# A change to a kernel

A Trainium2 kernel in Tile for eight cores. Each change is traced through the code before it is run; then its result is given, and at the end why.

## The inputs

From the reference program:

~~~python
kernel_name = 'mk_prb_d1_jaxref_r8_21286a'
~~~

The reference program's inputs, by name, type and shape, before any split over the cores:

~~~text
L0_attn_x: bfloat16 [4, 1024, 128]
L0_attn_Wqkv: bfloat16 [128, 384]
L0_attn_Wproj: bfloat16 [128, 128]
L0_ffn_Wg: bfloat16 [128, 512]
L0_ffn_bg: bfloat16 [512]
L0_ffn_Wu: bfloat16 [128, 512]
L0_ffn_bu: bfloat16 [512]
L0_ffn_Wd: bfloat16 [512, 128]
L0_ffn_bd: bfloat16 [128]
L0_ffn_Wq: bfloat16 [128, 512]
L0_ffn_keys: bfloat16 [4, 64, 2, 64]
L0_ffn_down_embed: bfloat16 [512, 128]
L0_ffn_up_embed: bfloat16 [512, 128]
~~~

## The kernel

This version passes the check below.

~~~python
DEBUG=True
import numpy as np
import ml_dtypes
import concourse.bass as bass
import concourse.tile as tile
from concourse import mybir
BF = mybir.dt.bfloat16
F32 = mybir.dt.float32
I32 = mybir.dt.int32
ALU = mybir.AluOpType
ACTF = mybir.ActivationFunctionType
AX = mybir.AxisListType
ET = mybir.EngineType
NH, DH, C = 16, 8, 128
T = 1024
NKT = 8
SCALE = 1.0 / float(np.sqrt(8.0))
LIMIT = 75.0 * float(np.sqrt(8.0))
def input_shard_spec():
    return {"L0_attn_x": (("core_a", "core_b"), None, None)}
def _tables():
    bf = ml_dtypes.bfloat16
    hm = (np.arange(128)[:, None] // DH == np.arange(NH)[None, :]).astype(np.float32)
    hm8 = (np.arange(128)[:, None] % 64 // DH == np.arange(8)[None, :]).astype(np.float32)
    con = np.concatenate([np.eye(128, dtype=np.float32), hm, hm8], axis=1)
    inv = 1.0 / 10000.0 ** (np.arange(0, DH, 2, dtype=np.float32) / DH)
    fr = np.arange(T, dtype=np.float32)[None, :] * inv[:, None]
    cos = np.tile(np.repeat(np.cos(fr), 2, axis=0), (NH, 1))
    sin = np.tile(np.repeat(np.sin(fr), 2, axis=0), (NH, 1))
    rope = np.stack([cos, sin], axis=1)
    par = np.repeat(np.array([[0.0], [1.0]], np.float32), NH, axis=1)
    return con.astype(bf), rope.astype(bf), par.astype(bf)
def kernel(tc: tile.TileContext, ins: dict, outs: list) -> None:
    nc = tc.nc
    out = outs[0]
    con_np, rope_np, par_np = _tables()
    con_d = nc.inline_tensor(con_np, name="c_con")
    rope_d = nc.inline_tensor(rope_np, name="c_rope")
    par_d = nc.inline_tensor(par_np, name="c_par")
    eng = {ET.PE, ET.Activation, ET.DVE, ET.Pool, ET.SP}
    with (
        tc.sbuf_pool(name="const", bufs=1) as cp,
        tc.sbuf_pool(name="work", bufs=2) as wp,
        tc.sbuf_pool(name="pp", bufs=8) as ppool,
        tc.psum_pool(name="sc", bufs=2) as scp,
        tc.psum_pool(name="ya", bufs=2) as yap,
        tc.psum_pool(name="ms", bufs=2) as msp,
        tc.manual_schedule(engines=eng),
    ):
        x_sb = cp.tile([128, NKT, C], BF, name="x_sb")
        xv = ins["L0_attn_x"][0].rearrange("(p kt) c -> p kt c", kt=NKT)
        nc.sync.dma_start(out=x_sb[:, 0:4, :], in_=xv[:, 0:4, :])
        nc.scalar.dma_start(out=x_sb[:, 4:8, :], in_=xv[:, 4:8, :])
        con = cp.tile([128, 136 + NH], BF, name="con")
        nc.sync.dma_start(out=con[:], in_=con_d[:])
        ident = con[:, 0:128]
        hm = con[:, 128 : 128 + NH]
        hm8 = con[:, 128 + NH : 136 + NH]
        wqkv = cp.tile([128, 384], BF, name="wqkv")
        nc.sync.dma_start(out=wqkv[:], in_=ins["L0_attn_Wqkv"][:, :])
        down = cp.tile([128, 4, 128], BF, name="down")
        nc.sync.dma_start(out=down[:], in_=ins["L0_ffn_down_embed"].rearrange("(p a) d -> p a d", a=4))
        wq = cp.tile([128, 512], BF, name="wq")
        nc.sync.dma_start(out=wq[:], in_=ins["L0_ffn_Wq"][:, :])
        rope = cp.tile([128, 2, T], BF, name="rope")
        nc.sync.dma_start(out=rope[:], in_=rope_d[:])
        keys = cp.tile([128, 2, 128], BF, name="keys")
        nc.sync.dma_start(out=keys[:], in_=ins["L0_ffn_keys"].rearrange("h k p n -> (h k) (p n)").rearrange("(a r) f -> r a f", a=2))
        wg = cp.tile([128, 512], BF, name="wg")
        nc.sync.dma_start(out=wg[:], in_=ins["L0_ffn_Wg"][:, :])
        bgu = cp.tile([128, 8], BF, name="bgu")
        nc.sync.dma_start(out=bgu[:, 0:4], in_=ins["L0_ffn_bg"].rearrange("(p a) -> p a", a=4))
        nc.sync.dma_start(out=bgu[:, 4:8], in_=ins["L0_ffn_bu"].rearrange("(p a) -> p a", a=4))
        wu = cp.tile([128, 512], BF, name="wu")
        nc.sync.dma_start(out=wu[:], in_=ins["L0_ffn_Wu"][:, :])
        wd = cp.tile([128, 4, 128], BF, name="wd")
        nc.sync.dma_start(out=wd[:], in_=ins["L0_ffn_Wd"].rearrange("(p a) d -> p a d", a=4))
        up = cp.tile([128, 4, 128], BF, name="up")
        nc.sync.dma_start(out=up[:], in_=ins["L0_ffn_up_embed"].rearrange("(p a) d -> p a d", a=4))
        par_sp = nc.sync.partition_id() % 2
        par_act = nc.scalar.partition_id() % 2
        par_dve = nc.vector.partition_id() % 2
        parow = cp.tile([1, NH], BF, name="parow")
        nc.sync.dma_start(out=parow[:], in_=par_d[bass.ds(par_sp, 1)])
        xo = cp.tile([128, 4, C], BF, name="xo")
        xov = ins["L0_attn_x"][0].rearrange("(g p two) c -> two p g c", two=2, p=128)
        nc.sync.dma_start(out=xo[:], in_=xov[bass.ds(par_sp, 1)].rearrange("o p g c -> (o p) g c"))
        wproj = cp.tile([128, 128], BF, name="wproj")
        nc.sync.dma_start(out=wproj[:], in_=ins["L0_attn_Wproj"][:, :])
        bd = cp.tile([128, 128], BF, name="bd")
        nc.sync.dma_start(out=bd[:], in_=ins["L0_ffn_bd"][:].unsqueeze(0).to_broadcast([128, 128]))
        wz = cp.tile([128, 512], BF, name="wz")
        nc.gpsimd.memset(wz[:], 0.0)
        eps = cp.tile([128, 1], F32, name="eps")
        nc.gpsimd.memset(eps[:], 1e-5)
        xnT = cp.tile([128, T + 8], BF, name="xnT")
        nc.gpsimd.memset(xnT[:, 0:1], 0.0)
        vaug = cp.tile([128, NKT, NH, 9], BF, name="vaug")
        nc.gpsimd.memset(vaug[:, :, :, 8:9], 1.0)
        pz = [cp.tile([128, NH, 128], BF, name=f"pz{i}") for i in range(2)]
        wrot = cp.tile([128, 256], BF, name="wrot")
        hmx = cp.tile([128, 8, 128], BF, name="hmx")
        dact = cp.tile([128, 1], F32, name="dact")
        nc.scalar.activation(out=dact[:], in_=eps[:], func=ACTF.Sqrt)
        dummy = scp.tile([128, 512], F32, name="dummy", tag="sc")
        def heat(n):
            for _ in range(n):
                nc.tensor.matmul(dummy[:], lhsT=wz[:, 0:128], rhs=wz[:], start=True, stop=True)
        st = cp.tile([128, NKT, 6], F32, name="st")
        mv = cp.tile([128, NKT, 2], F32, name="mv")
        sd = cp.tile([128, NKT], F32, name="sd")
        rstd = cp.tile([128, NKT], F32, name="rstd")
        nmr = cp.tile([128, NKT], F32, name="nmr")
        xn = cp.tile([128, NKT, C], BF, name="xn")
        downT = cp.tile([128, 4, 128], BF, name="downT")
        wqT = cp.tile([128, 4, 128], BF, name="wqT")
        keysT = cp.tile([128, 256], BF, name="keysT")
        wqs = cp.tile([128, 4, 128], BF, name="wqs")
        wqk = cp.tile([128, 512], BF, name="wqk")
        bcol = cp.tile([128, 8], F32, name="bcol")
        def bst(kt):
            nc.vector.bn_stats(out=st[:, kt, :], in_=x_sb[:, kt, :])
        def bag(kt):
            nc.vector.bn_aggr(out=mv[:, kt, :], in_=st[:, kt, :])
        def sq(hf):
            ks = slice(hf * 4, hf * 4 + 4)
            nc.scalar.activation(out=sd[:, ks], in_=mv[:, ks, 1], func=ACTF.Sqrt, bias=eps[:])
        def rcp(hf):
            ks = slice(hf * 4, hf * 4 + 4)
            nc.vector.reciprocal(out=rstd[:, ks], in_=sd[:, ks])
        def norm(kt, e):
            e.tensor_scalar(out=xn[:, kt, :], in0=x_sb[:, kt, :], scalar1=mv[:, kt, 0:1], scalar2=rstd[:, kt : kt + 1], op0=ALU.subtract, op1=ALU.mult)
        def norm_act(kt):
            nc.scalar.activation(out=xn[:, kt, :], in_=x_sb[:, kt, :], func=ACTF.Identity, scale=rstd[:, kt : kt + 1], bias=nmr[:, kt : kt + 1])
        heat(6)
        wv2 = wqkv[:, 0:256].rearrange("p (i two) -> p i two", two=2)
        wr2 = wrot[:].rearrange("p (i two) -> p i two", two=2)
        nc.gpsimd.tensor_scalar(out=wr2[:, :, 0], in0=wv2[:, :, 1], scalar1=-1.0, scalar2=None, op0=ALU.mult)
        nc.gpsimd.tensor_copy(out=wr2[:, :, 1], in_=wv2[:, :, 0])
        for kt in range(4):
            bst(kt)
        for kt in range(4):
            bag(kt)
        sq(0)
        bst(4)
        bst(5)
        rcp(0)
        bst(6)
        nc.vector.scalar_tensor_tensor(out=nmr[:, 0:1], in0=mv[:, 0, 0:1], scalar=-1.0, in1=rstd[:, 0:1], op0=ALU.mult, op1=ALU.mult)
        bst(7)
        for kt in range(4, 8):
            bag(kt)
        norm(3, nc.gpsimd)
        pd = msp.tile([128, 4, 128], BF, name="pd", tag="ms")
        for c in range(4):
            nc.tensor.transpose(out=pd[:, c, :], in_=down[:, c, :], identity=ident)
        nc.scalar.copy(out=downT[:], in_=pd[:])
        norm_act(0)
        sq(1)
        nc.scalar.activation(out=dact[:], in_=eps[:], func=ACTF.Silu)
        norm(1, nc.vector)
        norm(2, nc.vector)
        rcp(1)
        norm(7, nc.gpsimd)
        norm(4, nc.vector)
        norm(5, nc.vector)
        norm(6, nc.vector)
        nc.gpsimd.tensor_copy(out=wqs[:].rearrange("d h (p n) -> d p h n", p=2), in_=wq[:].rearrange("d (p h n) -> d p h n", p=2, h=4))
        heat(3)
        pts = [yap.tile([128, 4, 128], BF, name="pt", tag="ya") for _ in range(2)]
        for kt in (0, 1, 2, 3):
            nc.tensor.transpose(out=pts[0][:, kt, :], in_=xn[:, kt, :], identity=ident)
        heat(1)
        for kt in (4, 5, 6, 7):
            nc.tensor.transpose(out=pts[1][:, kt % 4, :], in_=xn[:, kt, :], identity=ident)
        pk = msp.tile([128, 2, 128], BF, name="pk", tag="ms")
        for a in range(2):
            nc.tensor.transpose(out=pk[:, a, :], in_=keys[:, a, :], identity=ident)
        pw = scp.tile([128, 4, 128], BF, name="pw", tag="sc")
        for h in range(4):
            nc.tensor.transpose(out=pw[:, h, :], in_=wqs[:, h, :], identity=ident)
        heat(3)
        for hf, pr_ in enumerate((par_dve, par_act)):
            ov_ = xnT[:, bass.ds(hf * 4 + 1 - pr_, 1024)].rearrange("c (p k) -> c k p", k=8)[:, 0:4, :]
            if hf == 0:
                nc.vector.tensor_copy(out=ov_, in_=pts[0][:])
            else:
                nc.scalar.copy(out=ov_, in_=pts[1][:])
        nc.vector.tensor_copy(out=wqT[:], in_=pw[:])
        nc.scalar.copy(out=keysT[:], in_=pk[:].rearrange("p a b -> p (a b)"))
        xoT = xnT[:, 0:T].rearrange("c (i two) -> c i two", two=2)[:, :, 1]
        nc.gpsimd.tensor_copy(out=bcol[:], in_=bgu[:])
        nc.gpsimd.tensor_copy(out=hmx[:], in_=hm8.unsqueeze(2).to_broadcast([128, 8, 128]))
        nc.gpsimd.tensor_copy(out=vaug[0:1, 0, :, 8], in_=parow[:])
        for z_ in pz:
            nc.gpsimd.memset(z_[:, :, 0:64], 0.0)
        act = cp.tile([128, 4, 512], BF, name="act")
        se = cp.tile([128, 4, 512], BF, name="se")
        rq = rope[:].rearrange("c s (i two) -> c s i two", two=2)
        q1 = wp.tile([128, 512], BF, name="q1")
        q2 = wp.tile([128, 512], BF, name="q2")
        qr = cp.tile([128, 512], BF, name="qr")
        k1 = wp.tile([128, 1024], BF, name="k1")
        k2 = wp.tile([128, 1024], BF, name="k2")
        kT = cp.tile([128, T], BF, name="kT")
        qz = cp.tile([128, 8, 512], BF, name="qz")
        wg4 = wg[:].rearrange("d (m a) -> d a m", a=4)
        wu4 = wu[:].rearrange("d (m a) -> d a m", a=4)
        sgs = {}
        pus = {}
        def do_ht(c):
            ph = msp.tile([128, 512], F32, name="ph", tag="ms")
            nc.tensor.matmul(ph[:], lhsT=downT[:, c, :], rhs=xoT, start=True, stop=True)
            nc.scalar.activation(out=se[:, c, :], in_=ph[:], func=ACTF.Silu)
        def do_g(c):
            pg = msp.tile([128, 512], F32, name="pg", tag="ms")
            nc.tensor.matmul(pg[:], lhsT=wg4[:, c, :], rhs=xoT, start=True, stop=True)
            sg = cp.tile([128, 512], BF, name=f"sg{c}")
            nc.scalar.activation(out=sg[:], in_=pg[:], func=ACTF.Silu, bias=bcol[:, c : c + 1])
            sgs[c] = sg
        def u_mm(c):
            pus[c] = msp.tile([128, 512], F32, name="pu", tag="ms")
            nc.tensor.matmul(pus[c][:], lhsT=wu4[:, c, :], rhs=xoT, start=True, stop=True)
        def u_ev(c):
            nc.vector.scalar_tensor_tensor(out=act[:, c, :], in0=pus[c][:], scalar=bcol[:, 4 + c : 5 + c], in1=sgs[c][:], op0=ALU.add, op1=ALU.mult)
        def do_qz(g, e):
            s = slice(g * 128, g * 128 + 128)
            e.tensor_tensor(out=qz[:, :, s], in0=qr[:, s].unsqueeze(1).to_broadcast([128, 8, 128]), in1=hmx[:], op=ALU.mult)
        def k_mm(hf, ka, kb):
            s = slice(hf * 512, hf * 512 + 512)
            nc.tensor.matmul(ka, lhsT=wqkv[:, 128:256], rhs=xnT[:, s], start=True, stop=True)
            nc.tensor.matmul(kb, lhsT=wrot[:, 128:256], rhs=xnT[:, s], start=True, stop=True)
        def k_rope(hf, ka, kb):
            s = slice(hf * 512, hf * 512 + 512)
            nc.vector.tensor_tensor(out=k1[:, s], in0=ka, in1=rope[:, 0, s], op=ALU.mult)
            nc.vector.tensor_tensor(out=k2[:, s], in0=kb, in1=rope[:, 1, s], op=ALU.mult)
            nc.vector.tensor_tensor(out=kT[:, s], in0=k1[:, s], in1=k2[:, s], op=ALU.add)
        def v_mm(hf, pv):
            for j in range(4):
                kt = hf * 4 + j
                nc.tensor.matmul(pv[:, j, :, :].rearrange("p h d -> p (h d)"), lhsT=xnT[:, kt * 128 : kt * 128 + 128], rhs=wqkv[:, 256:384], start=True, stop=True)
        def v_ev(hf, pv):
            nc.vector.tensor_copy(out=vaug[:, hf * 4 : hf * 4 + 4, :, 0:8], in_=pv[:])
        xb = cp.tile([128, 4, C], F32, name="xb")
        def do_xb():
            nc.gpsimd.tensor_tensor(out=xb[:], in0=xo[:], in1=bd[:].unsqueeze(1).to_broadcast([128, 4, 128]), op=ALU.add)
        ffn = cp.tile([128, 4, C], F32, name="ffn")
        S = [dict() for _ in range(4)]
        def xo_g(g):
            return xnT[:, g * 256 : g * 256 + 256].rearrange("c (i two) -> c i two", two=2)[:, :, 1]
        def e0(g):
            d = S[g]
            sim = msp.tile([128, 8, 64], F32, name="sim", tag="ms")
            nc.tensor.matmul(sim[:].rearrange("p a b -> p (a b)"), lhsT=xo_g(g), rhs=wqk[:], start=True, stop=True)
            d["sim"] = sim
        def e0v(g):
            d = S[g]
            sim = d["sim"]
            mx = cp.tile([128, 8, 8], F32, name=f"mx{g}")
            for i in range(8):
                nc.vector.max(out=mx[:, i, :], in_=sim[:, i, :])
            cen = cp.tile([128, 352], F32, name=f"cen{g}")
            mxb = mx[:, :, 0:1]
            nc.vector.tensor_tensor(out=cen[:, 0:256].rearrange("p (h k) -> p h k", h=4), in0=sim[:, 4:8, :], in1=mxb[:, 4:8].to_broadcast([128, 4, 64]), op=ALU.subtract)
            nc.vector.tensor_tensor(out=cen[:, 256:288].rearrange("p (h k) -> p h k", h=4), in0=sim[:, 0:4, 0:8], in1=mxb[:, 0:4].to_broadcast([128, 4, 8]), op=ALU.subtract)
            nc.vector.tensor_tensor(out=cen[:, 288:352].rearrange("p (h k) -> p h k", h=8), in0=mx[:], in1=mxb.to_broadcast([128, 8, 8]), op=ALU.subtract)
            d["cen"] = cen
        def e1(g):
            d = S[g]
            ex = cp.tile([128, 352], F32, name=f"ex{g}")
            nc.scalar.activation(out=ex[:], in_=d["cen"][:], func=ACTF.Exp)
            d["ey"] = ex[:, 0:256].rearrange("p (h k) -> p h k", h=4)
            d["e8"] = ex[:, 256:288].rearrange("p (h k) -> p h k", h=4)
            d["et"] = ex[:, 288:352].rearrange("p (h k) -> p h k", h=8)
        def e2a(g):
            d = S[g]
            pr = cp.tile([128, 4, 8, 8], F32, name=f"pr{g}")
            nc.gpsimd.tensor_tensor(out=pr[:], in0=d["et"][:, 0:4, :].unsqueeze(3).to_broadcast([128, 4, 8, 8]), in1=d["et"][:, 4:8, :].unsqueeze(2).to_broadcast([128, 4, 8, 8]), op=ALU.mult)
            d["pr"] = pr
        def e2b(g):
            d = S[g]
            p8 = cp.tile([128, 4, 8], F32, name=f"p8{g}")
            for h in range(4):
                nc.vector.max(out=p8[:, h, :], in_=d["pr"][:, h, :, :].rearrange("p a b -> p (a b)"))
            d["p8"] = p8
        def e2c(g):
            d = S[g]
            z = cp.tile([128, 4], F32, name=f"z{g}")
            nc.vector.tensor_reduce(out=z[:], in_=d["p8"][:], axis=AX.X, op=ALU.add)
            d["z"] = z
        def e2d(g):
            d = S[g]
            rz = cp.tile([128, 4], F32, name=f"rz{g}")
            nc.vector.reciprocal(out=rz[:], in_=d["z"][:])
            d["rz"] = rz
        def e2e(g):
            d = S[g]
            exn = cp.tile([128, 4, 8], F32, name=f"exn{g}")
            nc.gpsimd.tensor_tensor(out=exn[:], in0=d["e8"], in1=d["rz"][:].unsqueeze(2).to_broadcast([128, 4, 8]), op=ALU.mult)
            d["exn"] = exn
            d["E"] = cp.tile([128, 4, 8, 64], F32, name=f"E{g}")
            d["W"] = cp.tile([128, 4, 512], BF, name=f"W{g}")
            d["ws"] = cp.tile([128, 4], F32, name=f"ws{g}")
        def e2t(g):
            d = S[g]
            thr = cp.tile([128, 4], F32, name=f"thr{g}")
            nc.vector.scalar_tensor_tensor(out=thr[:], in0=d["p8"][:, :, 7], scalar=1.0 - 2.0**-20, in1=d["rz"][:], op0=ALU.mult, op1=ALU.mult)
            d["thr"] = thr
        def e3(g, h):
            d = S[g]
            nc.gpsimd.tensor_tensor(out=d["E"][:, h], in0=d["ey"][:, h, :].unsqueeze(1).to_broadcast([128, 8, 64]), in1=d["exn"][:, h, :].unsqueeze(2).to_broadcast([128, 8, 64]), op=ALU.mult)
        def e4(g, h):
            d = S[g]
            e2_ = d["E"][:, h].rearrange("p a b -> p (a b)")
            nc.vector.scalar_tensor_tensor(out=d["W"][:, h, :], in0=e2_, scalar=d["thr"][:, h : h + 1], in1=e2_, op0=ALU.is_ge, op1=ALU.mult, accum_out=d["ws"][:, h : h + 1])
        def e4r(g):
            d = S[g]
            wt = cp.tile([128, 4], F32, name=f"wt{g}")
            nc.gpsimd.tensor_scalar(out=wt[:], in0=d["ws"][:], scalar1=-1.0, scalar2=1.0, op0=ALU.mult, op1=ALU.add)
            nc.gpsimd.tensor_tensor(out=d["W"][:, :, 511], in0=d["W"][:, :, 511], in1=wt[:], op=ALU.add)
        def e5(g):
            d = S[g]
            W4 = d["W"][:].rearrange("p h (m a) -> p h a m", a=4)
            gT = [msp.tile([128, 4, 64], F32, name="gT", tag="ms") for _ in range(2)]
            for c in range(4):
                for h in range(4):
                    for r in range(2):
                        rs_ = slice(r * 64, r * 64 + 64)
                        nc.tensor.matmul(gT[r][:, c, :], lhsT=W4[rs_, h, c, :], rhs=con[rs_, r * 64 : r * 64 + 64], start=(h == 0), stop=(h == 3))
            d["gT"] = gT
        def e5a(g):
            d = S[g]
            A = cp.tile([128, 4, 128], BF, name=f"A{g}")
            for r in range(2):
                o = g * 128 + r * 64
                nc.vector.tensor_tensor(out=A[:, :, r * 64 : r * 64 + 64], in0=d["gT"][r][:], in1=se[:, :, o : o + 64], op=ALU.mult)
            d["A"] = A
        def e6(g):
            d = S[g]
            tsl = slice(g * 128, g * 128 + 128)
            po = msp.tile([128, 128], F32, name="po", tag="ms")
            for c in range(4):
                nc.tensor.matmul(po[:], lhsT=act[:, c, tsl], rhs=wd[:, c, :], start=(c == 0), stop=False)
            for c in range(4):
                nc.tensor.matmul(po[:], lhsT=d["A"][:, c, :], rhs=up[:, c, :], start=False, stop=(c == 3))
            d["po"] = po
        def e6a(g):
            nc.vector.tensor_tensor(out=ffn[:, g, :], in0=S[g]["po"][:], in1=xb[:, g, :], op=ALU.add)
        ysl = cp.tile([128, 4, NH, DH], BF, name="ysl")
        flag = cp.tile([128, 1], I32, name="flag")
        G = {}
        def gd_pool():
            nc.gpsimd.memset(ysl[:], 0.0)
        def gd0():
            mqk = cp.tile([128, 2], F32, name="mqk")
            nc.vector.tensor_reduce(out=mqk[:, 0:1], in_=qr[:], axis=AX.X, op=ALU.max, apply_absolute_value=True)
            G["mqk"] = mqk
        def gd1():
            nc.vector.tensor_reduce(out=G["mqk"][:, 1:2], in_=kT[:], axis=AX.X, op=ALU.max, apply_absolute_value=True)
        def gd2a():
            bnd = cp.tile([128, 128], BF, name="bnd")
            nc.vector.tensor_tensor(out=bnd[:], in0=G["mqk"][:, 0:1].to_broadcast([128, 128]), in1=G["mqk"][:, 1:2].to_broadcast([128, 128]), op=ALU.mult)
            G["bnd"] = bnd
        def gd2b():
            G["pbn"] = msp.tile([128, NH], F32, name="pbn", tag="ms")
            nc.tensor.matmul(G["pbn"][:], lhsT=G["bnd"][:], rhs=hm, start=True, stop=True)
        def gd2c():
            bmx = cp.tile([128, 1], F32, name="bmx")
            nc.vector.tensor_reduce(out=bmx[:], in_=G["pbn"][:], axis=AX.X, op=ALU.max)
            nc.vector.tensor_scalar(out=flag[:], in0=bmx[:], scalar1=LIMIT, scalar2=None, op0=ALU.is_gt)
        def gd_if():
            rv = nc.values_load(flag[0:1, 0:1], engines=[ET.PE, ET.Activation, ET.DVE, ET.Pool, ET.SP], min_val=0, max_val=1)
            with tc.If(rv > 0):
                cm = cp.tile([128, 256], BF, name="cm")
                nc.gpsimd.memset(cm[:], 0.0)
                nc.gpsimd.affine_select(out=cm[:], in_=cm[:], pattern=[[-1, 256]], compare_op=ALU.is_ge, fill=-1e30, base=1, channel_multiplier=2)
                pad = cp.tile([1, NH], BF, name="pad")
                nc.gpsimd.tensor_scalar(out=pad[:], in0=parow[:], scalar1=1e30, scalar2=-1e30, op0=ALU.mult, op1=ALU.add)
                on1 = cp.tile([1, 128], BF, name="on1")
                nc.gpsimd.memset(on1[:], 1.0)
                with tc.For_i(0, NH, 1) as h:
                    qh = wp.tile([128, 4, 128], BF, name="qh")
                    nc.vector.tensor_tensor(out=qh[:], in0=qr[:].rearrange("c (g q) -> c g q", g=4), in1=con[:, bass.ds(h + 128, 1)].unsqueeze(2).to_broadcast([128, 4, 128]), op=ALU.mult)
                    for g in range(4):
                        n = 256 * (g + 1)
                        halves = [(a, min(512, n - a)) for a in range(0, n, 512)]
                        rm = wp.tile([128, 2], F32, name="rm")
                        sls = []
                        for i, (a, w) in enumerate(halves):
                            sl = msp.tile([128, 512], F32, name="sl", tag="ms")
                            last = a + w == n
                            nc.tensor.matmul(sl[:, 0:w], lhsT=qh[:, g, :], rhs=kT[:, a : a + w], start=True, stop=False, skip_group_check=True)
                            if last:
                                nc.tensor.matmul(sl[:, w - 256 : w], lhsT=ident, rhs=cm[:], start=False, stop=(a > 0), skip_group_check=True)
                            if a == 0:
                                nc.tensor.matmul(sl[:, 0:1], lhsT=on1[:], rhs=pad[:, 0:1], start=False, stop=True, skip_group_check=True)
                            nc.vector.tensor_reduce(out=rm[:, i : i + 1], in_=sl[:, 0:w], axis=AX.X, op=ALU.max)
                            sls.append(sl)
                        nm = wp.tile([128, 1], F32, name="nm")
                        nc.vector.tensor_reduce(out=nm[:], in_=rm[:, 0 : len(halves)], axis=AX.X, op=ALU.max)
                        nc.vector.tensor_scalar(out=nm[:], in0=nm[:], scalar1=-SCALE, scalar2=None, op0=ALU.mult)
                        pe = wp.tile([128, 1024], BF, name="pe")
                        for sl, (a, w) in zip(sls, halves):
                            nc.scalar.activation(out=pe[:, a : a + w], in_=sl[:, 0:w], func=ACTF.Exp, scale=SCALE, bias=nm[:])
                        pT = msp.tile([128, 8, 128], BF, name="pT", tag="ms")
                        for kt in range(2 * g + 2):
                            nc.tensor.transpose(out=pT[:, kt, :], in_=pe[:, kt * 128 : kt * 128 + 128], identity=ident)
                        pS = wp.tile([128, 8, 128], BF, name="pS")
                        nc.scalar.copy(out=pS[:, 0 : 2 * g + 2, :], in_=pT[:, 0 : 2 * g + 2, :])
                        py = msp.tile([128, 9], F32, name="py", tag="ms")
                        for kt in range(2 * g + 2):
                            nc.tensor.matmul(py[:], lhsT=pS[:, kt, :], rhs=vaug[:, kt, bass.ds(h, 1), :].rearrange("p o e -> p (o e)"), start=(kt == 0), stop=(kt == 2 * g + 1))
                        ry = wp.tile([128, 1], F32, name="ry")
                        nc.vector.reciprocal(out=ry[:], in_=py[:, 8:9])
                        nc.vector.tensor_scalar(out=ysl[:, g, bass.ds(h, 1), :].rearrange("p o e -> p (o e)"), in0=py[:, 0:8], scalar1=ry[:], scalar2=None, op0=ALU.mult)
        chunks = []
        for g in range(4):
            for kt in [2 * g, 2 * g + 1] + list(range(2 * g)):
                if kt == 2 * g + 1:
                    chunks.append((g, kt, 0, 16, 64))
                else:
                    chunks.append((g, kt, 0, 8, 0))
                    chunks.append((g, kt, 8, 16, 0))
        NCH = len(chunks)
        first_of = {}
        last_of = {}
        for n, ch in enumerate(chunks):
            first_of.setdefault(ch[0], n)
            last_of[ch[0]] = n
        scs, Ps, yas = {}, {}, {}
        def score(n):
            g, kt, lo, hi, q0 = chunks[n]
            w = 128 - q0
            nm = (hi - lo) // 2
            m0 = lo // 2
            sc = scp.tile([128, 2, nm, w], F32, name="sc", tag="sc")
            for r in range(2):
                rs_ = slice(r * 64, r * 64 + 64)
                nc.tensor.matmul(sc[:, r], lhsT=kT[rs_, kt * 128 : kt * 128 + 128], rhs=qz[rs_, m0 : m0 + nm, g * 128 + q0 : g * 128 + 128], start=True, stop=True)
            scs[n] = sc
        def expo(n):
            g, kt, lo, hi, q0 = chunks[n]
            if q0 == 0:
                P = ppool.tile([128, 8, 128], BF, name="P")
            else:
                P = pz[g % 2]
            nc.scalar.activation(out=P[:, :, q0:], in_=scs.pop(n)[:].rearrange("p r m q -> p (r m) q"), func=ACTF.Exp, scale=SCALE)
            Ps[n] = P
        def mask(n):
            g, kt, lo, hi, q0 = chunks[n]
            pm = Ps[n][:, :, q0 : q0 + 64]
            nc.gpsimd.affine_select(out=pm, in_=pm, pattern=[[0, hi - lo], [2, 64]], compare_op=ALU.is_ge, fill=0.0, base=1, channel_multiplier=-1)
        done = {}
        def pvm(n, part):
            g, kt, lo, hi, q0 = chunks[n]
            k = done.get(g, 0)
            done[g] = k + 1
            if k == 0:
                yas[g] = [yap.tile([128, NH, 9], F32, name="ya", tag="ya") for _ in range(2)]
            ya = yas[g]
            P = Ps[n]
            nm = (hi - lo) // 2
            js = list(range(hi - lo))
            js = js[part * len(js) // 2 : (part + 1) * len(js) // 2]
            for j in js:
                h = 8 * (j // nm) + lo // 2 + j % nm
                for r in range(2):
                    rs_ = slice(r * 64, r * 64 + 64)
                    nc.tensor.matmul(ya[r][:, h, :], lhsT=P[rs_, j, :], rhs=vaug[rs_, kt, h, :], start=(k == 0 and j == js[0]), stop=(k == npv[g] - 1), skip_group_check=True)
        tl = {}
        def t0a(g):
            ys = cp.tile([128, NH, 9], F32, name=f"ys{g}")
            nc.vector.tensor_copy(out=ys[:], in_=yas[g][0][:])
            tl[g] = ys
        def t0b(g):
            ys = tl[g]
            nc.vector.tensor_tensor(out=ys[:], in0=yas[g][1][:], in1=ys[:], op=ALU.add)
        def t0c(g):
            rs = cp.tile([128, NH], F32, name=f"rs{g}")
            nc.vector.reciprocal(out=rs[:], in_=tl[g][:, :, 8])
            tl[g] = (tl[g], rs)
        def t0d(g):
            ys, rs = tl[g]
            yn = cp.tile([128, NH, DH], BF, name=f"yn{g}")
            nc.vector.tensor_tensor(out=yn[:], in0=ys[:, :, 0:8], in1=rs[:].unsqueeze(2).to_broadcast([128, NH, DH]), op=ALU.mult)
            tl[g] = yn[:].rearrange("p h d -> p (h d)")
        def t1a(g):
            nc.vector.copy_predicated(out=tl[g], mask=flag[:].to_broadcast([128, 128]), data=ysl[:, g].rearrange("p h d -> p (h d)"))
        def t1b(g):
            pyT = msp.tile([128, 128], BF, name="pyT", tag="ms")
            nc.tensor.transpose(out=pyT[:], in_=tl[g], identity=ident)
            tl[g] = pyT
        def t1c(g):
            yT = cp.tile([128, 128], BF, name=f"yT{g}")
            nc.vector.tensor_copy(out=yT[:], in_=tl[g][:])
            tl[g] = yT
        def t2a(g):
            pf = msp.tile([128, 128], F32, name="pf", tag="ms")
            nc.tensor.matmul(pf[:], lhsT=tl[g][:], rhs=wproj[:], start=True, stop=True)
            tl[g] = pf
        resA = cp.tile([128, 3, C], BF, name="resA")
        resB = cp.tile([128, C], BF, name="resB")
        def t2b(g):
            res = resA[:, g, :] if g < 3 else resB[:]
            nc.vector.tensor_tensor(out=res, in0=tl[g][:], in1=ffn[:, g, :], op=ALU.add)
        ov = out.rearrange("b (g p par) c -> g p b (par c)", p=128, par=2)
        def sends(name, parts):
            every = cp.tile([128, len(parts), 8, C], BF, name=name)
            with tc.collective(replica_groups=[list(range(8))], shared_outs=[every[:]], sems=1) as cc:
                (recv,) = cc.sems
                inc = 0
                for i, (g, src) in enumerate(parts):
                    inc += cc.remote_dma_broadcast_einops(every[:, i], src, remote_sem=recv, repeat="R p f -> S p R f")
                cc.wait_inc(recv, inc, acquire=[every[:]])
            for i, (g, src) in enumerate(parts):
                nc.sync.dma_start(out=ov[g], in_=every[:, i].rearrange("p (b par) c -> p b (par c)", par=2))
        def sendA():
            sends("everyA", [(g, resA[:, g, :]) for g in range(3)])
        def sendB():
            sends("everyB", [(3, resB[:])])
        npv = {g: 2 * sum(1 for c in chunks if c[0] == g) for g in range(4)}
        ops = {}
        def op(name, eng_, dur, deps, fn, prio, al=(), fr=()):
            ops[name] = dict(name=name, eng=eng_, dur=dur, deps=list(deps), fn=fn, prio=prio, al=list(al), fr=list(fr))
        PE, ACT, DVE, POOL, SP = "PE", "ACT", "DVE", "POOL", "SP"
        W = {}
        FREE0 = {ACT: 0.3, POOL: 0.5, PE: 0.1, DVE: 0.3}
        SLACK = 0.3
        def mm(out_, lhsT, rhs):
            return lambda: nc.tensor.matmul(out_, lhsT=lhsT, rhs=rhs, start=True, stop=True)
        def ms_mm(key, lhsT, rhs):
            def f():
                W[key] = msp.tile([128, 512], F32, name=key, tag="ms")
                nc.tensor.matmul(W[key][:], lhsT=lhsT, rhs=rhs, start=True, stop=True)
            return f
        def ab_mm(key, c0, rhs):
            def f():
                W[key] = scp.tile([128, 1024], F32, name=key, tag="sc")
                nc.tensor.matmul(W[key][:, 0:512], lhsT=wqkv[:, c0 : c0 + 128], rhs=rhs, start=True, stop=True)
                nc.tensor.matmul(W[key][:, 512:1024], lhsT=wrot[:, c0 : c0 + 128], rhs=rhs, start=True, stop=True)
            return f
        def tt(out_, in0, in1, o_):
            return lambda: nc.vector.tensor_tensor(out=out_, in0=in0() if callable(in0) else in0, in1=in1, op=o_)
        def silu(out_, key, bias=None):
            def f():
                if bias is None:
                    nc.scalar.activation(out=out_, in_=W[key][:], func=ACTF.Silu)
                else:
                    nc.scalar.activation(out=out_, in_=W[key][:], func=ACTF.Silu, bias=bias)
            return f
        for c in range(4):
            sgs[c] = cp.tile([128, 512], BF, name=f"sg{c}")
        def big_mm(key, pool, tag, lhsT, rhs):
            def f():
                W[key] = pool.tile([128, 512], F32, name=key, tag=tag)
                nc.tensor.matmul(W[key][:], lhsT=lhsT, rhs=rhs, start=True, stop=True)
            return f
        for c in range(4):
            tg, pl = ("ya", yap) if c % 2 else ("ms", msp)
            op(f"ht{c}", PE, 0.28, [], big_mm(f"ph{c}", pl, tg, downT[:, c, :], xoT), (0.5, 0.65, 0.8, 0.81)[c], al=[(tg, f"ht{c}")])
            op(f"se{c}", ACT, 0.478, [f"ht{c}"], silu(se[:, c, :], f"ph{c}"), 0.1 * c, fr=[(tg, f"ht{c}")])
            op(f"g{c}", PE, 0.28, ["ht3"], big_mm(f"pg{c}", pl, tg, wg4[:, c, :], xoT), 0.82 + 0.01 * c, al=[(tg, f"g{c}")])
            op(f"sg{c}", ACT, 0.571, [f"g{c}"], silu(sgs[c][:], f"pg{c}", bcol[:, c : c + 1]), 1 + 0.1 * c, fr=[(tg, f"g{c}")])
        op("etab", ACT, 1.38, [f"se{c}" for c in range(4)] + [f"sg{c}" for c in range(4)], lambda: nc.scalar.activation(out=dact[:], in_=eps[:], func=ACTF.Exp), 2)
        op("qab", PE, 0.54, [], ab_mm("qab", 0, xoT), 0.6, al=[("sc", "qab")])
        op("kab", PE, 0.54, ["qab"], ab_mm("kab", 128, xnT[:, 0:512]), 0.7, al=[("sc", "kab")])
        op("q1", DVE, 0.602, ["qab"], tt(q1[:], lambda: W["qab"][:, 0:512], rq[:, 0, :, 1], ALU.mult), 0)
        op("q2", DVE, 0.602, ["qab"], tt(q2[:], lambda: W["qab"][:, 512:1024], rq[:, 1, :, 1], ALU.mult), 0.1, fr=[("sc", "qab")])
        op("qr", DVE, 0.335, ["q1", "q2"], tt(qr[:], q1[:], q2[:], ALU.add), 0)
        op("k01", DVE, 0.602, ["kab"], tt(k1[:, 0:512], lambda: W["kab"][:, 0:512], rope[:, 0, 0:512], ALU.mult), 0.2)
        op("k02", DVE, 0.602, ["kab"], tt(k2[:, 0:512], lambda: W["kab"][:, 512:1024], rope[:, 1, 0:512], ALU.mult), 0.3, fr=[("sc", "kab")])
        op("k0", DVE, 0.335, ["k01", "k02"], tt(kT[:, 0:512], k1[:, 0:512], k2[:, 0:512], ALU.add), 0.25)
        op("ka1", PE, 0.3, [], ms_mm("ka1", wqkv[:, 128:256], xnT[:, 512:1024]), 26, al=[("ms", "ka1")])
        op("kb1", PE, 0.3, [], ms_mm("kb1", wrot[:, 128:256], xnT[:, 512:1024]), 26.1, al=[("ms", "kb1")])
        op("k11", DVE, 0.602, ["ka1"], tt(k1[:, 512:1024], lambda: W["ka1"][:], rope[:, 0, 512:1024], ALU.mult), 3.0, fr=[("ms", "ka1")])
        op("k12", DVE, 0.602, ["kb1"], tt(k2[:, 512:1024], lambda: W["kb1"][:], rope[:, 1, 512:1024], ALU.mult), 3.0, fr=[("ms", "kb1")])
        op("k1", DVE, 0.335, ["k11", "k12"], tt(kT[:, 512:1024], k1[:, 512:1024], k2[:, 512:1024], ALU.add), 3.0)
        for g in range(4):
            op(f"qz{g}", DVE, 0.602, ["qr"], lambda g=g: do_qz(g, nc.vector), (0.1, 0.35, 3.2, 6.5)[g])
        def vmm(hf):
            def f():
                W[f"v{hf}"] = yap.tile([128, 4, NH, DH], F32, name=f"pv{hf}", tag="ya")
                v_mm(hf, W[f"v{hf}"])
            return f
        for hf in range(2):
            op(f"vm{hf}", PE, 0.3, ["g3"], vmm(hf), 0.9 + 0.1 * hf, al=[("ya", f"v{hf}")])
            op(f"v{hf}", DVE, 0.6, [f"vm{hf}"], lambda hf=hf: v_ev(hf, W[f"v{hf}"]), 0.5 + 0.1 * hf, fr=[("ya", f"v{hf}")])
        def r_mm(p):
            W[f"pq{p}"] = msp.tile([128, 256], F32, name="pq", tag="ms")
            ps = slice(p * 64, p * 64 + 64)
            for h in range(4):
                nc.tensor.matmul(W[f"pq{p}"][:, h * 64 : h * 64 + 64], lhsT=wqT[ps, h, :], rhs=keysT[ps, h * 64 : h * 64 + 64], start=True, stop=True)
        for p in range(2):
            op(f"rm{p}", PE, 0.35, [], lambda p=p: r_mm(p), 20 + p, al=[("ms", f"pq{p}")])
            op(f"r{p}", DVE, 0.331, [f"rm{p}"], lambda p=p: nc.vector.tensor_copy(out=wqk[:, p * 256 : p * 256 + 256], in_=W[f"pq{p}"][:]), 0.7, fr=[("ms", f"pq{p}")])
        for c in range(4):
            op(f"um{c}", PE, 0.3, [f"sg{c}"], lambda c=c: u_mm(c), 27 + c, al=[("ms", f"u{c}")])
            op(f"u{c}", DVE, 0.663, [f"um{c}", f"sg{c}"], lambda c=c: u_ev(c), 5 + 0.1 * c, fr=[("ms", f"u{c}")])
        op("xb", POOL, 1.1, ["mask0", "mask1", "mask2"], do_xb, 8)
        op("ysl0", POOL, 0.46, ["mask0", "mask1", "mask2"], gd_pool, 7)
        for g in range(4):
            op(f"e0m{g}", PE, 0.45, ["r0", "r1"], lambda g=g: e0(g), 25 + 3 * g, al=[("ms", f"sim{g}")])
            op(f"e0v{g}", DVE, 1.65, [f"e0m{g}"], lambda g=g: e0v(g), 2 + 0.8 * g, fr=[("ms", f"sim{g}")])
            op(f"e1{g}", ACT, 0.39, [f"e0v{g}", "etab"], lambda g=g: e1(g), -1)
            op(f"pr{g}", POOL, 0.57, [f"e1{g}"], lambda g=g: e2a(g), 1)
            op(f"p8{g}", DVE, 0.54, [f"pr{g}"], lambda g=g: e2b(g), 1)
            op(f"z{g}", DVE, 0.1, [f"p8{g}"], lambda g=g: e2c(g), 1)
            op(f"rz{g}", DVE, 0.094, [f"z{g}"], lambda g=g: e2d(g), 1)
            op(f"thr{g}", DVE, 0.073, [f"rz{g}", f"exn{g}"], lambda g=g: e2t(g), 1.2)
            op(f"exn{g}", POOL, 0.195, [f"rz{g}"], lambda g=g: e2e(g), 1)
            for h in range(4):
                op(f"E{g}{h}", POOL, 0.995, [f"exn{g}"], lambda g=g, h=h: e3(g, h), 2 + g + 0.1 * h)
                op(f"W{g}{h}", DVE, 0.663, [f"E{g}{h}", f"thr{g}"], lambda g=g, h=h: e4(g, h), 2.5 + g)
            op(f"wr{g}", POOL, 0.45, [f"W{g}{h}" for h in range(4)], lambda g=g: e4r(g), 1)
            op(f"gT{g}", PE, 0.55, [f"wr{g}"], lambda g=g: e5(g), 24 + 5 * g, al=[("ms", f"gTa{g}"), ("ms", f"gTb{g}")])
            op(f"A{g}", DVE, 0.67, [f"gT{g}"] + [f"se{c}" for c in range(4)], lambda g=g: e5a(g), 1.3, fr=[("ms", f"gTa{g}"), ("ms", f"gTb{g}")])
            op(f"po{g}", PE, 0.7, [f"A{g}"] + [f"u{c}" for c in range(4)], lambda g=g: e6(g), 23 + 5 * g, al=[("ms", f"po{g}")])
            op(f"ffn{g}", DVE, 0.2, [f"po{g}", "xb"], lambda g=g: e6a(g), 1.3, fr=[("ms", f"po{g}")])
        op("gd0", DVE, 0.602, ["qr"], gd0, 4.5)
        op("gd1", DVE, 1.135, ["k0", "k1", "gd0"], gd1, 4.5)
        op("gd2a", DVE, 0.2, ["gd1"], gd2a, 2)
        op("gd2b", PE, 0.25, ["gd2a"], gd2b, 21, al=[("ms", "pbn")])
        op("flag", DVE, 0.29, ["gd2b"], gd2c, 1, fr=[("ms", "pbn")])
        op("gd_if", "ALL", 0.45, ["flag", "ysl0", "v0", "v1"], gd_if, 0)
        for n, (g, kt, lo, hi, q0) in enumerate(chunks):
            kd = "k0" if kt < 4 else "k1"
            op(f"sc{n}", PE, 0.33, [kd, f"qz{g}"] + ([f"sc{n - 1}"] if n else []), lambda n=n: score(n), 0, al=[("sc", f"s{n}")])
            op(f"ex{n}", ACT, 0.904, [f"sc{n}", "etab"] + ([f"ex{n - 1}"] if n else []), lambda n=n: expo(n), n, fr=[("sc", f"s{n}")])
            src = f"ex{n}"
            if kt >= 2 * g:
                op(f"mask{n}", POOL, 0.607 if q0 == 0 else 1.089, [src], lambda n=n: mask(n), 0)
                src = f"mask{n}"
            for part in range(2):
                name = f"pv{n}_{part}"
                deps = [src, f"v{kt // 4}"]
                al = []
                first = first_of[g] + (3 if g else 0)
                fname = f"pv{first}_0"
                if name == fname:
                    al = [("ya", f"ya{g}0"), ("ya", f"ya{g}1")]
                    if g:
                        deps.append(f"t0b{g - 1}")
                else:
                    deps.append(fname)
                op(name, PE, 0.21, deps, lambda n=n, part=part: pvm(n, part), 40 + n * 0.1, al=al)
        for g in range(4):
            ns = [n for n, c in enumerate(chunks) if c[0] == g]
            pvs = [f"pv{n}_{part}" for n in ns for part in range(2)]
            op(f"t0a{g}", DVE, 0.22, pvs, lambda g=g: t0a(g), 0.01)
            op(f"t0b{g}", DVE, 0.22, [f"t0a{g}"], lambda g=g: t0b(g), 0.01, fr=[("ya", f"ya{g}0"), ("ya", f"ya{g}1")])
            op(f"t0c{g}", DVE, 0.17, [f"t0b{g}"], lambda g=g: t0c(g), 0.9)
            op(f"t0d{g}", DVE, 0.2, [f"t0c{g}"], lambda g=g: t0d(g), 0.9)
            op(f"t1a{g}", DVE, 0.2, [f"t0d{g}", "gd_if"], lambda g=g: t1a(g), 3)
            op(f"t1b{g}", PE, 0.35, [f"t1a{g}"], lambda g=g: t1b(g), 22 + 5 * g, al=[("ms", f"pyT{g}")])
            op(f"t1c{g}", DVE, 0.13, [f"t1b{g}"], lambda g=g: t1c(g), 1.4, fr=[("ms", f"pyT{g}")])
            op(f"t2a{g}", PE, 0.35, [f"t1c{g}", f"ffn{g}"], lambda g=g: t2a(g), 22 + 5 * g, al=[("ms", f"pf{g}")])
            op(f"t2b{g}", DVE, 0.2, [f"t2a{g}"], lambda g=g: t2b(g), 1.4, fr=[("ms", f"pf{g}")])
        masks = [o for o in ops if o.startswith("mask")]
        op("sendA", POOL, 2.5, [f"t2b{g}" for g in range(3)] + masks + ["wr3"], sendA, 50)
        op("sendB", POOL, 2.5, ["t2b3", "sendA"], sendB, 51)
        bufs = {"sc": 2, "ya": 2, "ms": 2}
        slots = {p: [0.0] * b for p, b in bufs.items()}
        count = {p: 0 for p in bufs}
        where = {}
        freet = {e: FREE0.get(e, 0.0) for e in (PE, ACT, DVE, POOL, SP)}
        end = {}
        todo = dict(ops)
        order = []
        INF = 1e9
        while todo:
            best = {}
            for o in todo.values():
                if any(d not in end for d in o["deps"]):
                    continue
                e = o["eng"]
                t = 0.0 if e == "ALL" else freet[e]
                for d in o["deps"]:
                    de = ops[d]["eng"]
                    lat = 0.0 if de == e == PE else (0.13 if de == e else 0.25 if de == PE else 0.2)
                    t = max(t, end[d] + lat)
                cnt = dict(count)
                for p, k in o["al"]:
                    t = max(t, slots[p][cnt[p] % bufs[p]])
                    cnt[p] += 1
                if o["eng"] == "ALL":
                    t = max([t] + slots["ms"])
                elif "flag" in end and "gd_if" not in end and any(p == "ms" for p, k in o["al"]):
                    t = INF
                if t < INF:
                    best.setdefault(e, []).append((t, o["prio"], o["name"]))
            pick = None
            for e, cands in best.items():
                tmin = min(c[0] for c in cands)
                if e == PE:
                    nxt = [c[0] for c in cands if c[2].startswith("sc")]
                    if nxt:
                        r = min(nxt)
                        keep = [c for c in cands if c[2].startswith("sc") or c[0] + ops[c[2]]["dur"] <= r + SLACK]
                        cands = keep
                        tmin = min(c[0] for c in cands)
                c = min((c for c in cands if c[0] <= tmin + 0.08), key=lambda c: (c[1], c[0]))
                if pick is None or c[0] < pick[0]:
                    pick = c
            t, _, name = pick
            o = todo.pop(name)
            if o["eng"] == "ALL":
                for e in (PE, ACT, DVE, POOL):
                    freet[e] = max(freet[e], t) + 0.45
                end[name] = t + 0.45
            else:
                end[name] = t + o["dur"]
                freet[o["eng"]] = end[name]
            for p, k in o["al"]:
                s_ = count[p] % bufs[p]
                count[p] += 1
                where[(p, k)] = s_
                slots[p][s_] = INF
            for p, k in o["fr"]:
                slots[p][where[(p, k)]] = end[name] + 0.2
            order.append((t, name))
        if DEBUG:
            for t, name in order:
                print(f"{t:7.2f} {ops[name]['eng']:5s} {name}")
        for _, name in order:
            ops[name]["fn"]()
~~~

## The check

Each version is built for the chip and then run in the instruction-level simulator with its race detector on. The run must end, and the outputs must be finite and agree with the reference within bounds. A version can fail by a data race, a semaphore race, a deadlock, NaN or inf, wrong values, a read of memory that it has not written, or a refusal by the build. The simulator fills memory that was never written with NaN and refuses most reads of bytes that still belong to an earlier tile. Tile gives a tile its slot at its first write; tiles of one tag take their slots in the order in which the code first writes them, while other ready work may be reordered; a deadlock over slots is found when the kernel is built. The race detector takes semaphore waits and drains, with what follows from them, as order. Queue order serves between TensorE's matmuls and transposes, except in the row-tile case below; on another engine it does not order a compute instruction's write after an earlier compute instruction's read, whatever the distance. It also counts as data races, when nothing orders them, two engines on one PSUM bank and 32-partition quadrant, reads included; two matmuls from different row tiles of one tiling mode into one bank and quadrant; and two Pool instructions in which different Q7 cores both read or both write the same 16 partitions, the cores being counted from each operand's start partition. A wait on an engine's compute instruction covers its earlier compute instructions. Most reads of SBUF or PSUM bytes last written under another tensor's name are refused, padding included.

## Change 1, to the kernel above

~~~diff
--- before.py
+++ after.py
@@ -41,7 +41,7 @@
     with (
         tc.sbuf_pool(name="const", bufs=1) as cp,
         tc.sbuf_pool(name="work", bufs=2) as wp,
-        tc.sbuf_pool(name="pp", bufs=8) as ppool,
+        tc.sbuf_pool(name="pp", bufs=10) as ppool,
         tc.psum_pool(name="sc", bufs=2) as scp,
         tc.psum_pool(name="ya", bufs=2) as yap,
         tc.psum_pool(name="ms", bufs=2) as msp,
@@ -526,6 +526,8 @@
         W = {}
         FREE0 = {ACT: 0.3, POOL: 0.5, PE: 0.1, DVE: 0.3}
         SLACK = 0.3
+        NPB = 10
+        AGE = 3.0
         def mm(out_, lhsT, rhs):
             return lambda: nc.tensor.matmul(out_, lhsT=lhsT, rhs=rhs, start=True, stop=True)
         def ms_mm(key, lhsT, rhs):
@@ -625,7 +627,7 @@
         for n, (g, kt, lo, hi, q0) in enumerate(chunks):
             kd = "k0" if kt < 4 else "k1"
             op(f"sc{n}", PE, 0.33, [kd, f"qz{g}"] + ([f"sc{n - 1}"] if n else []), lambda n=n: score(n), 0, al=[("sc", f"s{n}")])
-            op(f"ex{n}", ACT, 0.904, [f"sc{n}", "etab"] + ([f"ex{n - 1}"] if n else []), lambda n=n: expo(n), n, fr=[("sc", f"s{n}")])
+            op(f"ex{n}", ACT, 0.904, [f"sc{n}", "etab"] + ([f"ex{n - 1}"] if n else []), lambda n=n: expo(n), n, al=[("P", n)] if q0 == 0 else [], fr=[("sc", f"s{n}")])
             src = f"ex{n}"
             if kt >= 2 * g:
                 op(f"mask{n}", POOL, 0.607 if q0 == 0 else 1.089, [src], lambda n=n: mask(n), 0)
@@ -642,7 +644,9 @@
                         deps.append(f"t0b{g - 1}")
                 else:
                     deps.append(fname)
-                op(name, PE, 0.21, deps, lambda n=n, part=part: pvm(n, part), 40 + n * 0.1, al=al)
+                if part:
+                    deps.append(f"pv{n}_0")
+                op(name, PE, 0.21, deps, lambda n=n, part=part: pvm(n, part), 40 + n * 0.1, al=al, fr=[("P", n)] if part and q0 == 0 else [])
         for g in range(4):
             ns = [n for n, c in enumerate(chunks) if c[0] == g]
             pvs = [f"pv{n}_{part}" for n in ns for part in range(2)]
@@ -658,7 +662,7 @@
         masks = [o for o in ops if o.startswith("mask")]
         op("sendA", POOL, 2.5, [f"t2b{g}" for g in range(3)] + masks + ["wr3"], sendA, 50)
         op("sendB", POOL, 2.5, ["t2b3", "sendA"], sendB, 51)
-        bufs = {"sc": 2, "ya": 2, "ms": 2}
+        bufs = {"sc": 2, "ya": 2, "ms": 2, "P": NPB}
         slots = {p: [0.0] * b for p, b in bufs.items()}
         count = {p: 0 for p in bufs}
         where = {}
@@ -676,7 +680,7 @@
                 t = 0.0 if e == "ALL" else freet[e]
                 for d in o["deps"]:
                     de = ops[d]["eng"]
-                    lat = 0.0 if de == e == PE else (0.13 if de == e else 0.25 if de == PE else 0.2)
+                    lat = 0.0 if de == e and e in (PE, ACT) else (0.13 if de == e else 0.25 if de == PE else 0.2)
                     t = max(t, end[d] + lat)
                 cnt = dict(count)
                 for p, k in o["al"]:
@@ -698,7 +702,10 @@
                         keep = [c for c in cands if c[2].startswith("sc") or c[0] + ops[c[2]]["dur"] <= r + SLACK]
                         cands = keep
                         tmin = min(c[0] for c in cands)
-                c = min((c for c in cands if c[0] <= tmin + 0.08), key=lambda c: (c[1], c[0]))
+                key = lambda c: (c[1], c[0])
+                if e == PE:
+                    key = lambda c: (c[1] - (AGE * (freet[PE] - max(end[d] for d in ops[c[2]]["deps"])) if c[2].startswith("pv") else 0.0), c[0])
+                c = min((c for c in cands if c[0] <= tmin + 0.08), key=key)
                 if pick is None or c[0] < pick[0]:
                     pick = c
             t, _, name = pick
~~~

### Trace

1. The diff by hunk.
 - `ppool` goes from 8 to 10 buffers of tag `P`.
 - Constants `NPB = 10` and `AGE = 3.0` are added.
 - `ex{n}` now allocates `("P", n)` in the planner when `q0 == 0`.
 - `pv{n}_1` gains a dependency on `pv{n}_0` and frees `("P", n)` when `q0 == 0`.
 - `bufs` gains `"P": NPB`.
 - The same-engine latency in the planner becomes 0 for ACT as well as PE.
 - PE candidates whose names start with `pv` get a priority lowered by waiting time.
 - No engine instruction, operand, shape or semaphore is edited; the emission order and one pool size move.

2. Space. One `P` tile is [128, 8, 128] bf16, 8·128·2 = 2048 bytes per partition, so growth is 4096 bytes and the pool becomes 20 KiB. The large terms are: inputs, tables and early tiles about 39 KB (including `pz` 8192); `act`, `se`, `qr`, `kT`, `qz`, `sg*`, `xb`, `ffn` about 28 KB; four groups of about 19 KB each (`E` 8192, `W` 4096, `cen` and `ex` 1408 each); `everyA` 6144 and `everyB` 2048 plus small ones about 11 KB; the work pool about 22 KB. With `P` that is near 195 KB, about 190 KiB. The Trainium skill's SBUF page gives about 208 KiB usable, so the margin is well over 5 KiB. PSUM is unchanged: `sc` 2×2 banks, `ya` 2, `ms` 2, eight in all.

3. Do the planner's `P` entries match the code's allocations? `expo` calls `ppool.tile` only in `if q0 == 0`, and the `al` and `fr` entries carry the same condition. The chunk lists have 3, 7, 11 and 15 entries, 36 in all, with one `q0 == 64` chunk per group, so 32 tiles rotate through 10 slots. `ex{n}` depends on `ex{n-1}`, so tiles are first written in order of n. First trip: n=0 takes slot 0, n=1 slot 1, n=3 slot 2. Middle: n=11 is index 9, slot 9; n=13 is index 10 and reuses slot 0, set to `INF` at n=0 until `pv0_1` is picked. Last: n=35 is index 31, slot 1. The readers of a tile are its mask and both `pv` parts; the mask precedes `pv{n}_0`, which now precedes `pv{n}_1`. Every reader is emitted before a successor's first write.

4. Can the `KeyError` of `where[(p, k)]` arise? `pv{n}_1` depends through `src` on `ex{n}`, which fills `where[("P", n)]` when picked. It cannot.

5. Could the planner run dry, leaving `pick` as None? `ex` would have to wait on a `pv` that waits on a later `ex`. The first `pv` of group g>0 is `first_of[g] + 3`, so at most the tiles of the first two chunks plus that fourth one must be held, three of ten. For g=1 it is `pv6_0`, needing `ex6` and `t0b0`; `t0b0` needs the `pv` of chunks 0 to 2, all free to go. The same shape holds at `pv13_0` and `pv24_0`. When `ex` is blocked, both `sc` slots stay `INF`, the next `sc` is not a candidate, and the filter on `startswith("sc")` does not hold back `pv`. No cycle follows.

6. Does the earlier `pv` create a `ya` cycle with `vm1`? `pv0_0` takes both `ya` slots and could in principle precede `vm1`. Groups 0 and 1 use `kt` 0 to 3 and only `v0`, so they finish and release `ya`. Group 2 needs `v1` for `kt` 4 and 5. `vm1` has priority 1.0 and depends only on `g3`, while every `ex` waits for `etab`, which waits for all `sg`. `vm1` is therefore ready well before any `pv`, and an aged `pv` at 40 − 3·wait would need 13 µs to outrank it.

7. Accumulation order. In `pvm`, `k` counts emission; `start=(k == 0 and j == js[0])` must be the group's first matmul into each bank. All other `pv` names depend on `fname`, so `fname` is emitted with k=0. With r=0 and r=1 the two row tiles go to `ya[0]` and `ya[1]`, different banks. The single `start` per bank clears bits over that bank and all four quadrants; later columns overwrite first and then add, as the Trainium skill's PSUM page states. Reordering the remaining chunks changes only the summation order. `npv[g]` still equals two per chunk, and `t0a` waits for all of them.

8. `pz` is not modelled by the planner: `pz[g % 2]` is written by `ex2` and `ex12` (g=0, 2), and by `ex5` and `ex23` (g=1, 3). Could a later `ex` be emitted before the earlier group's `pv`, so that `pv` reads new data? For `ex23`: n=22 is index 19 and needs slot 9, freed by `pv11_1`, a group 2 op, which follows `t0b1` and thus `pv5_1`. That closes g=3 outright. For `ex12`: n=11 is index 9, so no slot reuse forces `pv2_1` first; only planned time does. `ex12` comes at least nine 0.904 µs steps after `ex2`, about 9 µs. `pv2` needs `mask2` (1.09 µs) and `v0`. PE spends about 0.33 µs per 0.904 µs step on scores, leaving more than 5 µs, and competing names sit at 20 to 31. After about 5 µs of waiting a `pv` at 40 outranks most of them. The aging term moves `pv2` earlier than fixed priority would. The suspicion closes on timing, not on a dependency; it is the weakest link.

9. The priority lambda takes `max(end[d] for d in ops[...]["deps"])` over `pv` only; each has deps, all in `end` because it is a candidate. `key` is used in the same loop pass. `keep` always holds an `sc` entry when formed. No Python fault appears.

10. Does zero ACT latency remove a needed wait? It affects planned times only. The instructions go through Tile, which tracks RAW, WAR and WAW and emits the waits, including release of a `P` or `sc` slot across engines.

11. `gd_if` with the new order: it needs all `ms` slots finite, and after `flag` no further `ms` allocation is taken. Pending `ms` tiles are freed by DVE ops that need no `ms` tile, among them `e0v`, `A`, `u`, `ffn`, `t2b`. `ysl0`, `v0` and `v1` remain its dependencies, and `t1a` follows it, so `ysl` and `flag` are written before use.

12. Weighing. No new operand appears; the slot model now agrees with the pool, which guards against a slot deadlock at build. The riskiest access is the reuse of `pz[0]` at `ex12`, held by some 9 µs of planned ACT time against an aged `pv2`. The new `P` reuse closes on `fr=[("P", n)]` in part 1 with its dependency on part 0. The forecast is a pass.

Verdict before the run: it passes the check (chance of passing: 85 in 100).

### Result

The version passed the check.

## Why change 1 passed

A near version deadlocked:

~~~text
concourse.bass_interp.DeadlockException: Deadlock detected!
Tile P_1473 (needed by I-1474, InstActivation from kernel.py::447) is waiting for a slot of tag 'P' (without tag= or offset=, a tile's tag is its name) of pool 'pp' (bufs=8); all of that tag's slots are held by P_1181, P_1221, P_1235, P_1286, P_1329, P_1359, P_1370, P_1405.
Tile sc_1495 (needed by I-1496, InstMatmult from kernel.py::439) is waiting for a slot of tag 'sc' (without tag= or offset=, a tile's tag is its name) of pool 'sc' (bufs=2); all of that tag's slots are held by sc_1425, sc_1476.
If the tiles on a line above must be live at the same time, raise bufs= for their tag or give some of them another tag.
[cut]
~~~

From that version to this one (the hunks that bear on the fault; one other is left out):

~~~diff
--- before.py
+++ after.py
@@ -42,5 +42,5 @@
         tc.sbuf_pool(name="const", bufs=1) as cp,
         tc.sbuf_pool(name="work", bufs=2) as wp,
-        tc.sbuf_pool(name="pp", bufs=8) as ppool,
+        tc.sbuf_pool(name="pp", bufs=10) as ppool,
         tc.psum_pool(name="sc", bufs=2) as scp,
         tc.psum_pool(name="ya", bufs=2) as yap,
@@ -527,4 +527,6 @@
         FREE0 = {ACT: 0.3, POOL: 0.5, PE: 0.1, DVE: 0.3}
         SLACK = 0.3
+        NPB = 10
+        AGE = 3.0
         def mm(out_, lhsT, rhs):
             return lambda: nc.tensor.matmul(out_, lhsT=lhsT, rhs=rhs, start=True, stop=True)
@@ -626,5 +628,5 @@
             kd = "k0" if kt < 4 else "k1"
             op(f"sc{n}", PE, 0.33, [kd, f"qz{g}"] + ([f"sc{n - 1}"] if n else []), lambda n=n: score(n), 0, al=[("sc", f"s{n}")])
-            op(f"ex{n}", ACT, 0.904, [f"sc{n}", "etab"] + ([f"ex{n - 1}"] if n else []), lambda n=n: expo(n), n, fr=[("sc", f"s{n}")])
+            op(f"ex{n}", ACT, 0.904, [f"sc{n}", "etab"] + ([f"ex{n - 1}"] if n else []), lambda n=n: expo(n), n, al=[("P", n)] if q0 == 0 else [], fr=[("sc", f"s{n}")])
             src = f"ex{n}"
             if kt >= 2 * g:
@@ -643,5 +645,7 @@
                 else:
                     deps.append(fname)
-                op(name, PE, 0.21, deps, lambda n=n, part=part: pvm(n, part), 40 + n * 0.1, al=al)
+                if part:
+                    deps.append(f"pv{n}_0")
+                op(name, PE, 0.21, deps, lambda n=n, part=part: pvm(n, part), 40 + n * 0.1, al=al, fr=[("P", n)] if part and q0 == 0 else [])
         for g in range(4):
             ns = [n for n, c in enumerate(chunks) if c[0] == g]
@@ -659,5 +663,5 @@
         op("sendA", POOL, 2.5, [f"t2b{g}" for g in range(3)] + masks + ["wr3"], sendA, 50)
         op("sendB", POOL, 2.5, ["t2b3", "sendA"], sendB, 51)
-        bufs = {"sc": 2, "ya": 2, "ms": 2}
+        bufs = {"sc": 2, "ya": 2, "ms": 2, "P": NPB}
         slots = {p: [0.0] * b for p, b in bufs.items()}
         count = {p: 0 for p in bufs}
~~~

The easiest place to break was the rotation of `P` tiles against the order in which the planner emits work.

The near version has `bufs=8`, `bufs = {"sc": 2, "ya": 2, "ms": 2}` and no `P` entries in the planner, so the planner could place an exponential and later scores ahead of the `pv` matmuls that release an older tile. Its message fits that: `P_1473` (I-1474) waits for one of eight held slots, and `sc_1495` (I-1496) waits for an `sc` slot. Likely I-1474 reads `sc_1425`, and the releasing `pv` matmuls stand behind I-1496 on TensorE; the message does not name them.

In the passing version `al=[("P", n)] if q0 == 0 else []` sets a slot to `INF`, and `fr=[("P", n)] if part and q0 == 0 else []` frees it only when `pv{n}_1` is picked, after `deps.append(f"pv{n}_0")`. An `ex` without a slot is no candidate. `NPB = 10` equals the pool's `bufs=10`.

The original kernel also lacked the entries; its planned times, with 0.13 between ACT operations, kept the order inside eight. The rule comes from the check's text and the message: slots are taken in code order, and a cycle is found at build. Ten buffers or `AGE` alone: not run.

On a chip. No chip run of this version is shown, and a pass in the simulator leaves that open.

The trace in hindsight. The forecast was right. Steps 3 to 5 decided it: `P` slots are modelled, and 32 tiles rotate through ten.

Step 8, "about 9 µs": nine steps of 0.904 are 8.1. Also "competing names sit at 20 to 31": `e0m3`, which depends only on `r0` and `r1`, is 25 + 9 = 34, `gT3` is 24 + 15 = 39, and `po3` is 38.

Step 10, "It affects planned times only": planned times set the emission order, and the near version, which has that zero ACT latency without `P` entries (no printed hunk changes it, and the hunk left out must be the one that uses the new `AGE`), deadlocked.

Step 11, "`t2b`" among pending frees: `t2a` follows `t1a`, which needs `gd_if`, so no such tile is pending.

Step 8 rested on timing, with no dependency between `pv2` and `ex12`; the pass settles the doubt for this build's order only.

To carry over. When a planner's timing or latency constants change, check that every rotating tile tag has allocate and free entries with the pool's real `bufs`, since an order that fitted by timing alone can turn into a slot deadlock.
